# A change to a kernel

A Trainium2 kernel in raw Bass. Each change is traced through the code before it is run; then its result is given, and at the end why.

## The inputs

From the reference program:

~~~python
kernel_name = 'mk_early_fusion_d1_tok_img768_r4_62c36d'
~~~

The reference program's inputs, by name, type and shape:

~~~text
x: float32 [4, 32, 128, 128]
txt: float32 [4, 128, 192]
L0_tok_conv_w: float32 [128, 32, 8, 8]
L0_tok_conv_b: float32 [128]
L0_tok_ln1_g: float32 [2, 128]
L0_tok_ln1_b: float32 [2, 128]
L0_tok_qkv_w: float32 [2, 128, 1536]
L0_tok_out_w: float32 [2, 512, 128]
L0_tok_out_b: float32 [2, 128]
L0_tok_ln2_g: float32 [2, 128]
L0_tok_ln2_b: float32 [2, 128]
L0_tok_ff1_w: float32 [2, 128, 512]
L0_tok_ff1_b: float32 [2, 512]
L0_tok_ff2_w: float32 [2, 512, 128]
L0_tok_ff2_b: float32 [2, 128]
L0_tok_lnf_g: float32 [128]
L0_tok_lnf_b: float32 [128]
L0_tok_head_w: float32 [128, 192]
L0_tok_head_b: float32 [192]
L0_attn_g: float32 [512, 512]
L0_attn_attention_mask: float32 [1, 512]
L0_attn_Wq: float32 [192, 192]
L0_attn_bq: float32 [192]
L0_attn_Wv: float32 [192, 192]
L0_attn_bv: float32 [192]
L0_ffn_norm_scale: float32 [192]
L0_ffn_gate_w: float32 [16, 192]
L0_ffn_gate_b: float32 [16]
L0_ffn_mlp1_w: float32 [16, 768, 192]
L0_ffn_mlp1_b: float32 [16, 768]
L0_ffn_mlp2_w: float32 [16, 192, 384]
L0_ffn_mlp2_b: float32 [16, 192]
~~~

## The kernel

This version passes the check below. Parts that the changes do not touch are left out, as marked.

~~~python
import concourse.bass as bass
from concourse import mybir
from contextlib import ExitStack
import math
P = 128
NB, NPIX, D, KT = 4, 256, 128, 16
NT_IMG = NB * NPIX // P
LAYERS, INNER, HD, MLP = 2, 512, 64, 512
NPAIR = INNER // P
C, NH, DH = 192, 12, 16
NT = 12
KEYB = 12
QS = 1536
CB = C - P
QG = 4
QW = QS // QG
STK = 52
STKW = 64
ROW2 = 64
E, TOPK, FF = 16, 4, 384
# ... lines 21 to 25 left out
COMB = C + CB
# ... lines 27 to 32 left out
LANE = [("conv", 0)]
for _l in range(LAYERS):
    LANE += [(_s, _l) for _s in ("T", "A", "Q", "B", "K", "W", "C", "T", "D1", "D2")]
# ... lines 36 to 54 stand in the diff
    ALU, ACT, AX = mybir.AluOpType, mybir.ActivationFunctionType, mybir.AxisListType
    ctx = ExitStack()
    with ctx:
        def sb(name, shape, dt=f32):
            return ctx.enter_context(nc.sbuf_tensor(name, shape, dt))
# ... lines 60 to 64 left out
        big = sb("big", [P, E * 2 * 768 + E * 3 * C])
        at = [0]
        def carve(n):
            at[0] += n
            return big[:, at[0] - n:at[0]]
        patch_sb = [carve(KT * NPIX).rearrange("p (k n) -> p k n", k=KT) for _ in range(NB)]
        convw_sb = carve(KT * D).rearrange("p (k d) -> p k d", k=KT)
        qkvw_sb = carve(LAYERS * 3 * INNER).rearrange("p (l n) -> p l n", l=LAYERS)
# ... lines 73 to 78 stand in the diff
        image_sb = [big[:, b * KT * NPIX:(b + 1) * KT * NPIX].rearrange("p (i n) -> p i n", i=4) for b in range(NB)]
        q_tok, v_tok = [[image_sb[t // 2][:, i, (t % 2) * INNER:(t % 2 + 1) * INNER] for t in range(NT_IMG)]
                        for i in range(2)]
        kT, qT = [[image_sb[b][:, i, :].rearrange("p (h n) -> p h n", h=NPAIR) for b in range(NB)] for i in (2, 3)]
        at[0] = 0
        v_perm = carve(NT * C).rearrange("p (t c) -> p t c", t=NT)
        w2_sb = carve(E * 3 * C)
        w1_tile = [carve(W1C) for _ in range(NW)]
        w1_t = [t[:, 0:768] for t in w1_tile]
        w1_h = [t[:, 768:W1C] for t in w1_tile]
        at[0] = NB * KT * NPIX
# ... lines 90 to 95 left out
        mid = sb("mid", [P, 8448 + NH * STKW])
# ... lines 97 to 99 left out
        vhead = [mid[:, 5 * QS + i * KEYB * 32:5 * QS + (i + 1) * KEYB * 32]
# ... lines 101 to 107 left out
        x_res = mid[:, 0:1024].rearrange("p (t d) -> p t d", t=NT_IMG)
        x_nrm = mid[:, 1024:2048].rearrange("p (t d) -> p t d", t=NT_IMG)
        ctx_bd = mid[:, 2048:4096].rearrange("p (b k d) -> p b k d", b=NB, k=NPAIR)
# ... lines 111 to 119 stand in the diff
        ej, sj, rowj, tmpj = [mid[:, 64 + i:65 + i] for i in range(4)]
        plan_cols = mid[:, 72:74]
        combT = mid[0:E, 2560:2560 + NT * P]
        b2_sb = mid[0:E, 8560:8560 + C]
        edges = mid[:, 8512:8512 + NT]
        w_all = mid[:, 6720:6720 + MT]
        tok_all = mid[:, 6784:6784 + MT]
        tok_idx = [mid[:, 6848 + i:6849 + i].bitcast(u32) for i in range(NW)]
        xtT = [mid[:, 384 + i * 256:640 + i * 256] for i in range(2)]
        glu = [mid[:, 896 + i * FF:1280 + i * FF] for i in range(2)]
        lin = [mid[:, 1664 + i * FF:2048 + i * FF] for i in range(2)]
# ... lines 131 to 138 left out
        h_res = sb("h_res", [P, NT, C])
        qv = sb("qv", [P, NT, 2 * C])
        cols_sb = sb("cols_sb", [P, 18])
        ident = sb("ident", [P, P])
# ... lines 143 to 147 left out
        gateb_sb = sb("gateb_sb", [CB + 1, E])
        nscale_sb = sb("nscale_sb", [P, C])
        iota_e = sb("iota_e", [P, E])
        token_no = sb("token_no", [P, NT])
        bucket0 = sb("bucket0", [P, E])
# ... lines 153 to 162 stand in the diff
        ss = sb("ss", [P, NH])
        nrm = sb("nrm", [P, NH])
        nrmc = sb("nrmc", [P, NH])
# ... lines 166 to 174 left out
        ln = sb("ln", [P, C])
# ... lines 176 to 181 left out
        tT = sb("tT", [P, 2 * P])
# ... lines 183 to 198 left out
        patch_in = [None, None] + [sem(f"patch_in{b}") for b in range(2, NB)]
# ... lines 200 to 202 left out
        consts_ready = sem("consts_ready")
        pool_step = sem("pool_step")
        dve_step = sem("dve_step")
        acc_ready, acc_taken = sem("acc_ready"), sem("acc_taken")
        act_ready, act_taken = sem("act_ready"), sem("act_taken")
# ... lines 208 to 212 left out
        mv_ready, rstd_ready = sem("mv_ready"), sem("rstd_ready")
# ... lines 214 to 223 left out
        lmv_ready, lrstd_ready = sem("lmv_ready"), sem("lrstd_ready")
# ... lines 225 to 244 left out
        NCONST = 17
        def head_base(n):
            return 4 * n - 6 if not isinstance(n, int) or n >= 2 else 1
        def held_wait(eng, s, value):
            if not isinstance(value, int):
                value = eng.snap(value)
                eng.wait_ge(consts_ready, NCONST)
# ... lines 252 to 265 left out
        def _(sp):
            for k in range(0, KT, KT // 4):
                ks = slice(k, k + KT // 4)
                sp.dma_start(convw_sb[:, ks, :], conv_w[:, ks, :]).then_inc(convw_in[k * 4 // KT], 16)
                sp.dma_start(patch_sb[0][:, ks, :], patches[0][:, ks, :]).then_inc(patch0_in[k * 4 // KT], 16)
            sp.dma_start(rows_sb, rows[:, 0:5 * D].broadcast_to([P, 5 * D])).then_inc(rows_in, 16)
            for k in range(0, KT, KT // 4):
                ks = slice(k, k + KT // 4)
                sp.dma_start(patch_sb[1][:, ks, :], patches[1][:, ks, :]).then_inc(patch1_in[k * 4 // KT], 16)
            for dst, src, s in ((cols_sb[:], cols, cols_in), (qkvw_sb, qkv_w, qkvw_in),
# ... lines 276 to 279 left out
                sp.dma_start(dst, src).then_inc(s, 16)
            for dst, src in ((wqva_sb, wqv_a), (wqvb_sb, wqv_b), (gatea_sb[:], gate_a), (gateb_sb[:], gate_b),
                             (nscale_sb[:], nscale.broadcast_to([P, C]))):
                sp.dma_start(dst, src).then_inc(small_in, 16)
            for b in range(NB):
                sp.dma_start(h_res[:, 3 * b + 2, :], txt[b]).then_inc(small_in, 16)
            sp.wait_ge(pool_step, 1)
            sp.dma_start(xs[SPARE:SPARE + NSPARE * P, :].rearrange("(t p) c -> p t c", p=P),
                         zero_rows[:].unsqueeze(1).broadcast_to([P, NSPARE, RW])).then_inc(spare_zero, 16)
            sp.dma_start(odd_sum.rearrange("(t p) c -> p t c", p=P),
                         zero_rows[:, 0:C].unsqueeze(1).broadcast_to([P, NT + 1, C])).then_inc(zero_sums, 16)
            sp.wait_ge(spare_zero, 16)
            for e in range(E):
                sp.dma_start(xs[e * BUCKET:(e + 1) * BUCKET, :].rearrange("(a b) c -> a (b c)", a=P),
                             xs[SPARE:SPARE + BUCKET, :].rearrange("(a b) c -> a (b c)", a=P)).then_inc(buckets_zero, 16)
            def stacks(n, par):
                sp.wait_ge(stack_ready, n + 1)
                if n >= 2:
                    sp.wait_ge(scores_ready, (n - 1) * KEYB)
                sp.dma_start_transpose(out=keysT[par].rearrange("c (h n) -> c h n", n=P), in_=key_flat).then_inc(stack_in, 16)
# ... lines 300 to 308 stand in the diff
                    sp.wait_ge(acc_taken, weights_read)
                    stacks(0, 0)
# ... lines 311 to 317 stand in the diff
                    for image in {None: (), NB - 1: (NB - 2, NB - 1), NB - 2: ()}.get(b, (b,)):
                        sp.wait_ge(v_out, 16 * sent)
                        ps_ = slice(image * (P // NB), (image + 1) * (P // NB))
                        sp.dma_start(v_perm[ps_], v_dram.rearrange("(t h) c -> t h c", h=NH)[ps_]).then_inc(v_in, 16)
            sp.wait_ge(v_in, 16 * NB)
            cat, wide = [t.rearrange(f"{a} c -> p e c", **k) for t, a, k in
                         ((w1_cat, "(e p)", dict(p=P)), (w1_a.rearrange("p (e c) -> e p c", e=E), "e p", {}))]
            narrow = w1_b[0:CB, :].rearrange("p (e c) -> p e c", e=E)
            pieces = [(w2_sb[:, k * (E // 2) * 3 * C:(k + 1) * (E // 2) * 3 * C],
                       w2[:, k * (E // 2) * 3 * C:(k + 1) * (E // 2) * 3 * C], w_in) for k in range(2)]
            pieces += [(cat[:, e:e + 4, 0:768], wide[:, e:e + 4, :], w1_joined) for e in range(0, E, 4)]
# ... lines 329 to 334 stand in the diff
                    dst, src, s = pieces[n - 2]
                    sp.dma_start(dst, src).then_inc(s, 16)
            sp.wait_ge(w1_joined, 16 * 6)
            sp.wait_ge(plan_ready, 1)
            def load_weights(j, q):
                if not isinstance(j, int) or j >= NW:
                    sp.wait_ge(h_done, j * 2 - (2 * NW - 2))
                row = sp.value_load(exrow_i[0:1, bass.ds(j, 1)], min_val=0, max_val=(E - 1) * P)
                sp.dma_start(w1_tile[q], w1_cat[bass.ds(row, P), :]).then_inc(w1_in[q], 16)
            def load_rows(j, q):
                if not isinstance(j, int) or j >= NW:
                    sp.wait_ge(x_read, j - (NW - 1))
                    sp.wait_ge(x_copied, j - (NW - 1))
                row = sp.value_load(row_i[0:1, bass.ds(j, 1)], min_val=0, max_val=SPARE + (NSPARE - 1) * P)
                sp.dma_start(xt[q], xs[bass.ds(row, P), :]).then_inc(x_in[q], 16)
            load_weights(0, 0)
            for k in range(2):
                sp.wait_ge(rows_out[k], 16 * (TOPK * NT // 2 + 1))
# ... lines 353 to 364 left out
        def _(pool):
            step = Chain(pool, pool_step)
            nc.gpsimd.memset(ident[:], 0.0).then_inc(consts_ready, 1)
            nc.gpsimd.memset(ones[:], 1.0).then_inc(consts_ready, 1)
            nc.gpsimd.memset(ones16[:], 1.0).then_inc(consts_ready, 1)
            pool.wait_ge(consts_ready, 3)
            nc.gpsimd.affine_select(out=ident[:], in_=ident[:], compare_op=ALU.not_equal, fill=1.0, base=0,
                                    pattern=[[-1, P]], channel_multiplier=1).then_inc(consts_ready, 1)
            nc.gpsimd.affine_select(out=tri[:], in_=ones16[:], compare_op=ALU.is_gt, fill=0.0, base=0,
                                    pattern=[[1, P]], channel_multiplier=-1).then_inc(consts_ready, 1)
            nc.gpsimd.memset(zero_rows[:], 0.0).then_inc(consts_ready, 1)
            nc.gpsimd.memset(phalf[:], 0.5).then_inc(consts_ready, 1)
            nc.gpsimd.memset(nhalf[:], -0.5).then_inc(consts_ready, 1)
            nc.gpsimd.memset(mid[:, 2048:4096], 0.0).then_inc(consts_ready, 1)
            nc.gpsimd.memset(seen[:], 0.0).then_inc(consts_ready, 1)
            nc.gpsimd.memset(euler[:], math.e).then_inc(consts_ready, 1)
# ... lines 381 to 387 stand in the diff
            step(nc.gpsimd.iota(zero_rows[:, TOKEN:RW].bitcast(u32), pattern=[[0, 1]], base=DUMP, channel_multiplier=1))
            for k in range(2):
                pool.dma_start(out[DUMP + k * CB:DUMP + (k + 1) * CB, :],
                               zero_rows[k * CB:(k + 1) * CB, 0:C]).then_inc(rows_out[k], 16)
            t_norm, before_attention = {}, [True] * NB
# ... lines 393 to 411 stand in the diff
                if stage == "T" and l < LAYERS:
                    pool.wait_ge(y_ready, t_norm[b])
                    off = D * (1 + l) if before_attention[b] else D * (3 + l)
                    before_attention[b] = not before_attention[b]
                    x = x_res[:, 2 * b:2 * b + 2, :]
                    nc.gpsimd.tensor_tensor(x, x, rows_sb[:, off:off + D].unsqueeze(1).broadcast_to([P, 2, D]),
                                            ALU.add).then_inc(xbias_ready, 1)
                if stage == "Q":
                    for t in (2 * b, 2 * b + 1):
                        qs += 1
                        pool.wait_ge(qrec_ready, qs)
                        v = q_tok[t].rearrange("p (h d) -> p h d", h=8)
                        nc.gpsimd.tensor_tensor(v, v, qrec[:, t, :].unsqueeze(2).broadcast_to([P, 8, HD]),
                                                ALU.mult).then_inc(qnorm_ready, 1)
                if stage in NORMS:
                    ln_rstd(norms, 2)
# ... lines 428 to 433 stand in the diff
            def head_v(n, r):
                nc.gpsimd.tensor_copy(vhead[r][:, :, 0:DH], v_perm[:, :, bass.ds(n * DH, DH)]).then_inc(vhead_ready, 1)
            def route(r):
                pool.wait_ge(onrm_ready, r + 1)
                hr = h_res[:, bass.ds(r, 1), :].rearrange("p a c -> p (a c)")
# ... lines 439 to 446 stand in the diff
            def base_add(r):
                hr = h_res[:, bass.ds(r, 1), :].rearrange("p a c -> p (a c)")
                nc.gpsimd.tensor_tensor(hr, hr, ln[:], ALU.add).then_inc(base_ready, 1)
            def weights(r):
                held_wait(pool, gd_ready, r + 1)
                nc.gpsimd.tensor_tensor(wexp[:], euler[:], gd[:], ALU.pow).then_inc(wexp_ready, 1)
# ... lines 453 to 470 left out
            pool.wait_ge(v_in, 16 * NB)
# ... lines 472 to 498 left out
            def expert(j, r, before=None):
# ... lines 500 to 505 left out
                nc.gpsimd.tensor_tensor(actv[r], prod[r], sig[r], ALU.mult).then_inc(actv_ready, 1)
            def add_rows(j, q, before):
# ... lines 508 to 511 left out
                nc.gpsimd.indirect_dma_start(
                    sums[r], bass.IndirectOffsetOnAxis(ap=tok_idx[q], axis=0), yt[q], None,
                    compute_op=ALU.add).then_inc(y_out[r], 16)
# ... lines 515 to 535 left out
            pool.dma_start(out[0:DUMP, :].rearrange("(a b) c -> a (b c)", b=6),
                           odd_sum[0:DUMP, :].rearrange("(a b) c -> a (b c)", b=6),
                           max_dma_last_dim=4608, accum_op=ALU.add).then_inc(sums_joined, 16)
            pool.wait_ge(sums_joined, 16)
        @block.tensor
        def _(pe):
            acc, acts, kts = [0], [0], [0]
            def acc_job():
                if acc[0] >= 2:
                    pe.wait_ge(acc_taken, acc[0] - 1)
                acc[0] += 1
                return bank((acc[0] - 1) % 2)
            def act_job():
                if acts[0] >= 2:
                    pe.wait_ge(act_taken, acts[0] - 1)
                acts[0] += 1
                return bank(2 + (acts[0] - 1) % 2)
# ... lines 553 to 560 stand in the diff
                    tile = [acc_job()[:, 0:D] for s in range(2)]
                    for k in range(KT):
                        if k * 4 % KT == 0:
                            pe.wait_ge(convw_in[k * 4 // KT], 16)
                            pe.wait_ge((patch0_in, patch1_in)[b][k * 4 // KT], 16)
                        for s in range(2):
                            last = nc.tensor.matmul(tile[s], patch_sb[b][:, k, s * P:s * P + P], convw_sb[:, k, :],
                                                    start=(k == 0), stop=(k == KT - 1))
                            if k == KT - 1:
                                last.then_inc(acc_ready, 1)
                if stage == "conv" and b >= 2:
                    pe.wait_ge(patch_in[b], 16)
                    for s in range(2):
# ... lines 574 to 577 left out
                        last.then_inc(acc_ready, 1)
                if stage == "T":
                    pe.wait_ge(y_ready, norm_of[b])
# ... lines 581 to 583 left out
                    last.then_inc(act_ready, 1)
                    t_job[b] = acts[0]
                if stage == "A":
                    if b == 0 and l == 0:
                        pe.wait_ge(qkvw_in, 16)
                    pe.wait_ge(act_taken, t_job[b])
                    for hp in range(2):
                        if kts[0] >= 2:
                            pe.wait_ge(kt_taken, kts[0] - 1)
# ... lines 593 to 601 left out
                    for t in mine:
                        o = act_job()
                        nc.tensor.matmul(o, yT[:, t * P:(t + 1) * P], qkvw_sb[:, l, 2 * INNER:3 * INNER],
                                         start=True, stop=True).then_inc(act_ready, 1)
                        o = acc_job()
                        nc.tensor.matmul(o, yT[:, t * P:(t + 1) * P], qkvw_sb[:, l, 0:INNER],
                                         start=True, stop=True).then_inc(acc_ready, 1)
                    v_job[b] = acts[0]
                if stage == "B":
                    pe.wait_ge(kt_taken, kt_of[b])
                    for t in mine:
                        if trks:
                            pe.wait_ge(trk_taken, trks)
                        if ctxws:
                            pe.wait_ge(ctxw_taken, ctxws)
# ... lines 617 to 631 left out
                if stage == "W":
                    pe.wait_ge(tokw_in, 16 * 4)
                    pe.wait_ge(acc_taken, ctx_job[b])
                    pe.wait_ge(trk_taken, trks)
                    if ctxws:
                        pe.wait_ge(ctxw_taken, ctxws)
# ... lines 638 to 643 left out
                if stage == "K":
                    pe.wait_ge(trk_taken, trk_of[b])
                    pe.wait_ge(act_taken, v_job[b])
# ... lines 647 to 651 left out
                    last.then_inc(acc_ready, 1)
                    ctx_job[b] = acc[0]
                if stage == "C":
                    pe.wait_ge(ctxw_taken, ctxw_of[b])
                    pe.wait_ge(trq_taken, trq_of[b])
                    for s in range(2):
# ... lines 658 to 661 left out
                        last.then_inc(acc_ready, 1)
                if stage == "D1":
                    pe.wait_ge(act_taken, t_job[b])
                    for hp in range(2):
# ... lines 666 to 670 left out
                        last.then_inc(act_ready, 1)
                    hid_job[b] = acts[0]
                if stage == "D2":
                    pe.wait_ge(act_taken, hid_job[b])
                    for t in mine:
                        o = acc_job()[:, 0:D]
# ... lines 677 to 679 left out
                        last.then_inc(acc_ready, 1)
                if stage == "H":
                    pe.wait_ge(act_taken, t_job[b])
                    for t in mine:
                        o = acc_job()[:, 0:C]
                        nc.tensor.matmul(o, yT[:, t * P:(t + 1) * P], headw_sb, start=True, stop=True).then_inc(acc_ready, 1)
                if stage == "PT":
# ... lines 687 to 703 stand in the diff
            SETS = [ps[:, 0:QS], ps[:, QS:2 * QS]]
            oacc = bank(6)
            def scores(n_par, kb, s):
# ... lines 707 to 724 left out
            def out_transpose(r, job):
                pe.wait_ge(tr_taken, job)
# ... lines 727 to 730 left out
            def t_transpose(r, par, job):
                pe.wait_ge(tr_taken, job)
                pe.wait_ge(t_ready, r + 1)
                nc.tensor.transpose(b7[:, 0:P], t_row[par][:, 0:P], ident[:])
                nc.tensor.transpose(b7[0:CB, P:2 * P], t_row[par][:, P:C], ident[:]).then_inc(tr_ready, 1)
            def logits(job):
                pe.wait_ge(tr_taken, job)
                nc.tensor.matmul(b7[:, 0:E], tT[:, 0:P], gatea_sb[:], start=True, stop=False)
                nc.tensor.matmul(b7[:, 0:E], tT[0:CB + 1, P:2 * P], gateb_sb[:], start=False, stop=True).then_inc(tr_ready, 1)
            def ranks(r, job):
                pe.wait_ge(tr_taken, job)
# ... lines 742 to 744 left out
            def counts(job):
                pe.wait_ge(tr_taken, job)
                pe.wait_ge(slots_ready, NT)
                nc.tensor.matmul(b7[:, 0:E], ones16[:], seen[:], start=True, stop=True).then_inc(tr_ready, 1)
            def pe_head(n, par, old=True, last=False):
# ... lines 750 to 756 left out
                for kb in range(0, KEYB, 2):
# ... lines 758 to 776 left out
                    if last:
                        if kb == 0: out_transpose(n - 1, base + 1)
                        if kb == 4: ranks(n - 2, base + 3)
# ... lines 780 to 785 stand in the diff
            pe.wait_ge(b1_in, 16)
            pe.wait_ge(trk_taken, trks)
            pe.wait_ge(ctxw_taken, ctxws)
            nc.tensor.transpose(b7[:, 0:E * 6], b1_rows, ident[0:E * 6, 0:E * 6]).then_inc(tr_ready, 1)
# ... lines 790 to 833 left out
            def x_transpose(j, q, n_loaded):
# ... lines 835 to 837 left out
                nc.tensor.transpose(o[:, P:2 * P], xt[q][:, P:2 * P], ident[:]).then_inc(x_read, 1)
# ... lines 839 to 900 left out
        def _(act):
            acts = [0]
            def act_job():
                acts[0] += 1
# ... lines 905 to 911 stand in the diff
                    half[b] = i + 1
                    g, o = ((i % 2) * 4 + l, (i % 2) * 4 + 2 + l) if l < LAYERS else (8, 9)
                    src = act_job()
                    nc.scalar.activation(yT[:, b * NPIX:(b + 1) * NPIX], src[:, 0:NPIX], ACT.Identity,
                                         bias=cols_sb[:, o:o + 1], scale=cols_sb[:, g:g + 1]).then_inc(act_taken, 1)
                if stage == "A":
                    for hp in range(2):
                        act.wait_ge(kmax_ready, kts + 1)
                        for s in range(2):
                            h = 2 * hp + s
                            last = nc.scalar.activation(kT[b][:, h, :], bank(4 + kts % 2)[:, s * NPIX:(s + 1) * NPIX], ACT.Exp,
# ... lines 923 to 925 left out
                    for t in (2 * b, 2 * b + 1):
                        src = act_job()
                        nc.scalar.activation(v_tok[t], src, ACT.Identity).then_inc(act_taken, 1)
                    for s in range(2):
                        act.wait_ge(acc_taken, acc + s + 1)
                        nc.scalar.activation(q_tok[2 * b + s], q_tok[2 * b + s], ACT.Exp).then_inc(qexp_ready, 1)
                if stage == "B":
                    for t in (2 * b, 2 * b + 1):
                        trks += 1
                        act.wait_ge(trk_ready, trks)
                        nc.scalar.activation(k_tok[:, t, :], bank(7), ACT.Identity).then_inc(trk_taken, 1)
                if stage == "D1":
                    for hp in range(2):
                        src = act_job()
                        for s in range(2):
                            h = 2 * hp + s
                            last = nc.scalar.activation(mlp_hid[:, h, b * NPIX:(b + 1) * NPIX], src[:, s * NPIX:(s + 1) * NPIX],
                                                        ACT.Gelu, bias=cols_sb[:, 10 + 4 * l + h:11 + 4 * l + h])
# ... lines 944 to 951 stand in the diff
                for kb in range(KEYB):
                    act.wait_ge(scores_ready, n * KEYB + (kb + 1))
                    if not isinstance(n, int) or n * KEYB + kb >= 4:
# ... lines 955 to 958 left out
            def sums_copy(n):
                act.wait_ge(probs_used, n * KEYB)
                nc.scalar.activation(o_acc[:], bank(6)[:, 0:QW], ACT.Identity).then_inc(oacc_ready, 1)
# ... lines 962 to 965 left out
            for i, cols_ in enumerate((slice(0, (NT - 2) * P), slice((NT - 2) * P, NT * P))):
                act.wait_ge(combT_psum, i + 1)
                nc.scalar.activation(combT[:, cols_], ps[0:E, cols_], ACT.Identity).then_inc(combT_ready, 1)
            act.wait_ge(plan_ready, 1)
            def x_copy(j, q):
# ... lines 971 to 973 left out
                nc.scalar.activation(xtT[q % 2], o[:, 0:2 * P], ACT.Identity).then_inc(xT_ready, 1)
                nc.scalar.activation(w_all[:, bass.ds(j, 1)], xt[q][:, bass.ds(ex + COMB, 1)], ACT.Identity)
                nc.scalar.activation(tok_all[:, bass.ds(j, 1)], xt[q][:, TOKEN:RW].bitcast(u32),
                                     ACT.Identity).then_inc(x_copied, 1)
# ... lines 978 to 980 left out
            def y_tile(j, q, before=None):
# ... lines 982 to 985 left out
                nc.scalar.activation(yt[q], bank(5 + q % 2)[:, 0:C], ACT.Identity, scale=w_all[:, bass.ds(j, 1)]).then_inc(y_sb, 1)
                nc.scalar.activation(tok_idx[q], tok_all[:, bass.ds(j, 1)], ACT.Identity).then_inc(y_ready2, 1)
# ... lines 988 to 997 left out
            act.dma_start(out[0:DUMP, :].rearrange("(t p) c -> p t c", p=P), h_res[:]).then_inc(out_init, 16)
# ... lines 999 to 1014 left out
        def _(dve):
            step = Chain(dve, dve_step)
            acc, lns = [0], [0]
            def acc_job():
# ... lines 1019 to 1039 stand in the diff
                return ap.rearrange("p (h d) -> p h d", h=NH)
            def per_head(ap):
                return ap.unsqueeze(2).broadcast_to([P, NH, DH])
# ... lines 1043 to 1046 left out
            def prep_squares(n):
                qh = qv[:, bass.ds(n, 1), 0:C].rearrange("p a c -> p (a c)")
                step(nc.vector.tensor_tensor(sq[:], qh, qh, ALU.mult))
                nc.vector.reduce_sum(ss[:], heads(sq[:]), AX.X).then_inc(ss_ready, 1)
            def prep(n):
# ... lines 1052 to 1059 left out
                step(nc.vector.tensor_tensor(sq[:], qn[:], qn[:], ALU.mult))
                nc.vector.tensor_tensor(key_tok[:, :, 32:48], heads(qn[:]), key_tok[:, :, 0:16], ALU.subtract)
# ... lines 1062 to 1066 left out
                nc.vector.tensor_copy(pairs(qry_tok[:, :, 16:32]), halves(key_tok[:, :, 32:48]))
                step(nc.vector.tensor_tensor(key_tok[:, :, 49:50], aa[:].unsqueeze(2), key_tok[:, :, 48:49], ALU.subtract))
                nc.vector.tensor_copy(key_both[:, :, 1, 0:50], key_tok[:, :, 0:50])
# ... lines 1070 to 1077 stand in the diff
                    for t in mine:
                        src = acc_job()
                        nc.vector.tensor_tensor(x_res[:, t, :], src[:, 0:D], rows_sb[:, 0:D], ALU.add).then_inc(acc_taken, 1)
                    dve.wait_ge(acc_taken, acc[0])
                    image_norm(b)
                if stage == "T" and l < LAYERS:
                    biases += 1
                    bias_of[b] = biases
                if stage == "A":
                    for hp in range(2):
                        kts += 1
                        dve.wait_ge(kt_ready, kts)
# ... lines 1090 to 1093 left out
                    for t in mine:
                        src = acc_job().rearrange("p (h d) -> p h d", h=8)
                        step(nc.vector.reduce_max(qmax[:, t, :], src, AX.X))
                        nc.vector.tensor_tensor(q_tok[t].rearrange("p (h d) -> p h d", h=8), src,
                                                qmax[:, t, :].unsqueeze(2).broadcast_to([P, 8, HD]),
                                                ALU.subtract).then_inc(acc_taken, 1)
                if stage == "Q":
                    for t in mine:
                        qs += 1
                        dve.wait_ge(qexp_ready, qs)
                        step(nc.vector.reduce_sum(qsum[:, t, :], q_tok[t].rearrange("p (h d) -> p h d", h=8), AX.X))
                        nc.vector.reciprocal(qrec[:, t, :], qsum[:, t, :]).then_inc(qrec_ready, 1)
                if stage == "B":
                    for s in range(2):
                        trqs += 1
                        dve.wait_ge(trq_ready, trqs)
                        nc.vector.tensor_copy(qT[b][:, :, s * P:(s + 1) * P],
                                              bank(6).rearrange("p (h n) -> p h n", h=NPAIR)).then_inc(trq_taken, 1)
                if stage == "K":
                    src = acc_job().rearrange("p (h n) -> p h n", h=NPAIR)
                    nc.vector.tensor_copy(ctx_bd[0:HD, b, :, 0:HD], src[0:HD, :, 0:HD])
                    nc.vector.tensor_copy(ctx_bd[HD:P, b, :, HD:P], src[HD:P, :, HD:P]).then_inc(acc_taken, 1)
                    dve.wait_ge(kt_taken, kt_of[b])
                    step(nc.vector.reciprocal(krec[:, :, b:b + 1], ksum[:, :, b:b + 1]))
                    step(nc.vector.tensor_scalar(krec8[:, :, b:b + 1], krec[:, :, b:b + 1], HD ** -0.5, None, ALU.mult))
                if stage == "W":
                    ctxws += 1
                    dve.wait_ge(ctxw_ready, ctxws)
                    nc.vector.tensor_tensor(ctx_w[:, b, :, :], bank(7).rearrange("p (h n) -> p h n", h=NPAIR),
                                            krec8[:, :, b:b + 1].broadcast_to([P, NPAIR, D]),
                                            ALU.mult).then_inc(ctxw_taken, 1)
                if stage in ("C", "D2"):
                    dve.wait_ge(xbias_ready, bias_of[b])
                    for t in mine:
# ... lines 1128 to 1134 stand in the diff
                        src = acc_job()
                        nc.vector.tensor_tensor(h_res[:, t, :], src[:, 0:C], headb_sb, ALU.add).then_inc(acc_taken, 1)
                    dve.wait_ge(acc_taken, acc[0])
# ... lines 1138 to 1163 stand in the diff
            nc.vector.tensor_copy(b1_cols3[:, :, 0, :], b1_src[:, :, 0, :])
            nc.vector.tensor_scalar(b1_cols3[:, :, 1, :], b1_src[:, :, 1, :], 1.0, None, ALU.add).then_inc(tr_taken, 1)
            def output(r, job):
                dve.wait_ge(tr_ready, job + 1)
                src = b7[:, 0:QW].rearrange("p (c g d) -> p c g d", c=3, g=QG)
                step(nc.vector.reciprocal(o_rec[:].unsqueeze(3), src[:, :, :, 16:17]))
                dst = o_nrm[:].rearrange("p (g c d) -> p c g d", g=QG, c=3)
                nc.vector.tensor_tensor(dst, src[:, :, :, 0:DH], o_rec[:].unsqueeze(3).broadcast_to([P, 3, QG, DH]),
                                        ALU.mult).then_inc(onrm_ready, 1)
                nc.vector.tensor_copy(bank_mark[:], ones[:, 0:1]).then_inc(tr_taken, 1)
# ... lines 1174 to 1187 stand in the diff
                row = t_row[par]
                dve.wait_ge(rms_ready, r + 1)
                dve.wait_ge(rows_out[par], half * (16 * TOPK) + 16)
                nc.vector.scalar_tensor_tensor(row[:, 0:C], ln[:], rms[:], nscale_sb[:], ALU.mult,
                                               ALU.mult).then_inc(t_ready, 1)
                nc.vector.scalar_tensor_tensor(row[:, C:C + CB], ln[:, P:C], rms[:], nscale_sb[:, P:C], ALU.mult, ALU.mult)
                nc.vector.tensor_copy(row[:, TOKEN:RW].bitcast(u32), token_no[:, bass.ds(r, 1)])
            def tT_copy(job):
                dve.wait_ge(tr_ready, job + 1)
                nc.vector.tensor_copy(tT[:, 0:P], b7[:, 0:P])
                nc.vector.tensor_copy(tT[0:CB, P:2 * P], b7[0:CB, P:2 * P]).then_inc(tr_taken, 1)
            def choose(r, job):
                dve.wait_ge(tr_ready, job + 1)
                nc.vector.tensor_copy(logit[:], b7[:, 0:E]).then_inc(tr_taken, 1)
                held_wait(dve, tr_taken, job + 1)
                step(nc.vector.max(top8[:], logit[:]))
                nc.vector.tensor_scalar(gd[:], top8[:, 0:TOPK], top8[:, 0:1], None, ALU.subtract).then_inc(gd_ready, 1)
# ... lines 1205 to 1210 left out
            def place(r, par, job):
                dve.wait_ge(tr_ready, job + 1)
                nc.vector.tensor_tensor(slot_e[:], b7[:, 0:E], bucket0[:], ALU.add).then_inc(tr_taken, 1)
                dve.wait_ge(tr_taken, job + 1)
# ... lines 1215 to 1373 left out
~~~

## The check

Each version is built for the chip and then run in the instruction-level simulator with its race detector on. The run must end, and the outputs must be finite and agree with the reference within bounds. A version can fail by a data race, a semaphore race, a deadlock, NaN or inf, wrong values, a read of memory that it has not written, or a refusal by the build. The simulator fills memory that was never written with NaN and refuses most reads of bytes that still belong to an earlier tile.

## Change 1, to the kernel above

~~~diff
--- before.py
+++ after.py
@@ -36,19 +36,24 @@
 LANE += [("T", LAYERS), ("H", 0), ("PT", 0), ("PP", 0)]
 FIRST_LANE = LANE + [("S0", 0), ("S1", 0), ("S2", 0)]
 TEXT_LANE = [("N", 0), ("PT", 0), ("PP", 0)]
+CLOSE = [("PT", 0, 0), ("PP", 0, None), ("D2", 1, 3), ("H", 0, 1), ("T", LAYERS, 2), ("PP", 0, 0), ("T", LAYERS, 3),
+         ("PT", 0, 1), ("H", 0, 2), ("H", 0, 3), ("S0", 0, 0), ("PP", 0, 1), ("PT", 0, 2), ("PT", 0, 3),
+         ("S1", 0, 0), ("S2", 0, 0), ("PP", 0, 2), ("PP", 0, 3)]
 def schedule():
     lanes = [(len(LANE) - 5 + i, TEXT_LANE, None, (6 * i + 2, 6 * i + 5)) for i in range(2)]
     lanes += [(b, LANE if b else FIRST_LANE, b, (3 * b, 3 * b + 1)) for b in range(NB)]
     order = [(*lane[slot - start], b, tiles) for slot in range(len(LANE) + NB - 1)
              for start, lane, b, tiles in lanes if 0 <= slot - start < len(lane)]
     order[1:3] = [order[2], order[1]]
-    stages = [job[0] for job in order]
-    order.insert(stages.index("S1") + 1, order.pop(stages.index("S2")))
+    names = [job[:3] for job in order]
+    begin = names.index(("PP", 0, None), names.index(("PP", 0, None)) + 1)
+    named = dict(zip(names[begin:], order[begin:]))
+    order[begin:] = [named[name] for name in CLOSE]
     return order
 NORMS = ("conv", "C", "D2", "H", "N")
-ACC_JOBS = {"conv": 2, "A": 2, "K": 1, "C": 2, "D2": 2, "H": 2, "PP": 2}
-ACT_JOBS = {"T": 1, "A": 2, "D1": 2, "PT": 1}
-TOK_ACC = sum(ACC_JOBS.get(_s, 0) for _s, *_ in schedule())
+ACC_JOBS = {"conv": 2, "A": 2, "K": 1, "C": 2, "D2": 2, "H": 2}
+ACT_JOBS = {"T": 1, "A": 2, "D1": 2, "PT": 1, "PP": 2}
+TOK_ACC, TOK_ACT = [sum(_jobs.get(_s, 0) for _s, *_ in schedule()) for _jobs in (ACC_JOBS, ACT_JOBS)]
 def fusion_kernel(nc, patches, conv_w, cols, rows, qkv_w, out_w, ff1_w, ff2_w, head_w, txt,
                   wqv_a, wqv_b, gate_a, gate_b, nscale, w1_a, w1_b, w2, b2, out, xs):
     f32, f16, i32, u32 = mybir.dt.float32, mybir.dt.float16, mybir.dt.int32, mybir.dt.uint32
@@ -73,6 +78,7 @@
         outw_sb = carve(LAYERS * NPAIR * D).rearrange("p (l k d) -> p l k d", l=LAYERS, k=NPAIR)
         ff1w_sb = carve(LAYERS * MLP).rearrange("p (l n) -> p l n", l=LAYERS)
         ff2w_sb = carve(LAYERS * 4 * D).rearrange("p (l k d) -> p l k d", l=LAYERS, k=4)
+        hnT_more = big[:, at[0]:at[0] + 2 * NPIX]
         k_tok = carve(NT_IMG * INNER).rearrange("p (t n) -> p t n", t=NT_IMG)
         mlp_hid = carve(4 * NT_IMG * P).rearrange("p (h n) -> p h n", h=4)
         yT = carve(NT_IMG * P)
@@ -111,9 +117,9 @@
         ctx_w = mid[:, 4096:6144].rearrange("p (b k d) -> p b k d", b=NB, k=NPAIR)
         wqva_sb = mid[:, 6144:6528]
         wqvb_sb = mid[0:CB + 1, 6528:6912]
-        hnT_both = mid[:, 6912:7424].rearrange("p (s n) -> p s n", s=2)
-        hnT = [hnT_both[:, s, :] for s in range(2)]
-        h_nrm = [mid[:, 7424 + 192 * i:7616 + 192 * i] for i in range(2)]
+        hnT_both = [t.rearrange("p (s n) -> p s n", s=2) for t in (mid[:, 6912:7424], hnT_more)]
+        hnT = [[both[:, s, :] for s in range(2)] for both in hnT_both]
+        h_nrm = [[mid[:, base + 192 * i:base + 192 + 192 * i] for i in range(2)] for base in (7424, 8752)]
         rows_sb = mid[:, 7808:7808 + 5 * D]
         done_e, done_t = [mid[:, E * i:E * (i + 1)] for i in range(2)]
         over = mid[:, 128:128 + E * NT].rearrange("p (e t) -> p e t", e=E)
@@ -153,10 +159,8 @@
         euler = sb("euler", [P, TOPK])
         phalf = sb("phalf", [P, NT])
         nhalf = sb("nhalf", [P, NT])
-        stat = sb("stat", [P, 2, 6])
-        mv = sb("mv", [P, 2, 2])
-        vps = sb("vps", [P, 2])
-        rstd = sb("rstd", [P, 2])
+        stat, mv = [[sb(f"{name}{i}", [P, 2, n]) for i in range(2)] for name, n in (("stat", 6), ("mv", 2))]
+        vps, rstd = [[sb(f"{name}{i}", [P, 2]) for i in range(2)] for name in ("vps", "rstd")]
         sq = sb("sq", [P, C])
         qn = sb("qn", [P, C])
         cnt, tiles_e, ends = [qn[:, 16 * i:16 * i + 16] for i in range(3)]
@@ -300,9 +304,10 @@
                 sp.dma_start_transpose(out=qrysT[par][:, 0:8 * P].rearrange("c (j n) -> c j n", n=P),
                                        in_=qry_flat).then_inc(stack_in, 16)
             v_rows = v_dram.rearrange("(t p) c -> p t c", p=P)
-            jobs = sent = 0
+            jobs = acts = sent = 0
             for stage, _, b, tiles in schedule():
                 jobs += ACC_JOBS.get(stage, 0)
+                acts += ACT_JOBS.get(stage, 0)
                 if stage == "C":
                     weights_read = jobs
                 if stage == "S2":
@@ -311,7 +316,7 @@
                     sp.dma_start(b1_rows, w1_b[CB:CB + 1, :].rearrange("o (k c) -> (o k) c", c=P)).then_inc(b1_in, 16)
                     sp.dma_start(b2_sb, b2).then_inc(b2_in, 16)
                 if stage == "PP":
-                    sp.wait_ge(acc_taken, jobs)
+                    sp.wait_ge(act_taken, acts)
                     for t in tiles:
                         sp.dma_start(v_rows[:, t, :], qv[:, t, C:2 * C]).then_inc(v_out, 16)
                         sent += 1
@@ -329,6 +334,7 @@
             pieces += [(cat[HROW * half:HROW * half + CB, :, 768:W1C], narrow[:, :, half * FF:(half + 1) * FF], w1_joined)
                        for half in range(2)]
             sp.wait_ge(acc_taken, TOK_ACC)
+            sp.wait_ge(act_taken, TOK_ACT)
             for n in range(1, NT):
                 stacks(n, n % 2)
                 if 2 <= n < 2 + len(pieces):
@@ -381,7 +387,7 @@
             for dst, pat, per_partition in ((iota_e, [[1, E]], 0), (bucket0, [[BUCKET, E]], 0), (token_no, [[P, NT]], 1)):
                 nc.gpsimd.iota(dst[:], pattern=pat, base=0, channel_multiplier=per_partition,
                                allow_small_or_imprecise_dtypes=True).then_inc(consts_ready, 1)
-            for i, dst in enumerate((hnT[0], hnT[1], tT)):
+            for i, dst in enumerate((*hnT[0], tT)):
                 pool.wait_ge(consts_ready, NCONST - 3 + i)
                 nc.gpsimd.memset(dst[CB:CB + 1, P:2 * P], 1.0).then_inc(consts_ready, 1)
             pool.wait_ge(consts_ready, NCONST)
@@ -393,19 +399,29 @@
             pool.wait_ge(rows_in, 16)
             def ln_rstd(i, n):
                 pool.wait_ge(mv_ready, i + 1)
-                step(nc.gpsimd.tensor_scalar(vps[:, 0:n], mv[:, 0:n, 1], 1e-5, None, ALU.add))
-                nc.gpsimd.tensor_tensor(rstd[:, 0:n], vps[:, 0:n], nhalf[:, 0:n], ALU.pow).then_inc(rstd_ready, 1)
+                v, m, r = vps[i % 2], mv[i % 2], rstd[i % 2]
+                step(nc.gpsimd.tensor_scalar(v[:, 0:n], m[:, 0:n, 1], 1e-5, None, ALU.add))
+                nc.gpsimd.tensor_tensor(r[:, 0:n], v[:, 0:n], nhalf[:, 0:n], ALU.pow).then_inc(rstd_ready, 1)
             def norm_root(n):
                 pool.wait_ge(ss_ready, n + 1)
                 nc.gpsimd.tensor_tensor(nrm[:], ss[:], phalf[:, 0:NH], ALU.pow).then_inc(nrm_ready, 1)
-            norms, qs = 0, 0
-            for stage, l, b, _ in schedule():
-                if stage == "S0":
+            norms, qs, jobs = 0, 0, 0
+            for stage, l, b, tiles in schedule():
+                jobs += ACC_JOBS.get(stage, 0)
+                if stage == "K":
+                    ctx_jobs = jobs
+                if stage == "PT" and tiles[0] == 2:
+                    pool.wait_ge(acc_taken, ctx_jobs)
                     nc.gpsimd.memset(key_both[:, :, :, 50:52], -0.5).then_inc(consts_ready, 1)
                     nc.gpsimd.memset(key_both[:, :, :, STK:STKW], 0.0).then_inc(consts_ready, 1)
                     nc.gpsimd.memset(qry_tok[:, :, STK:STKW], 0.0).then_inc(consts_ready, 1)
                     nc.gpsimd.memset(qry_more[:, :, STK:P], 0.0).then_inc(consts_ready, 1)
                     nc.gpsimd.memset(qry_tok[:, :, 48:50], -0.5).then_inc(consts_ready, 1)
+                    for i, t in enumerate(hnT[1]):
+                        pool.wait_ge(consts_ready, NCONST + 5 + i)
+                        nc.gpsimd.memset(t[CB:CB + 1, P:2 * P], 1.0).then_inc(consts_ready, 1)
+                    pool.wait_ge(consts_ready, NCONST + 7)
+                if stage == "S0":
                     norm_root(0)
                 if stage == "S1":
                     norm_root(1)
@@ -428,6 +444,7 @@
                     norms += 1
                     t_norm[b] = norms
             pool.wait_ge(acc_taken, TOK_ACC)
+            pool.wait_ge(act_taken, TOK_ACT)
             for r in range(2):
                 step(nc.gpsimd.memset(vhead[r][:, :, 16:32], 0.0))
                 step(nc.gpsimd.memset(vhead[r][:, :, 16:17], 1.0))
@@ -439,8 +456,8 @@
                 nc.gpsimd.tensor_tensor(hr, hr, o_nrm[:], ALU.add).then_inc(h_ready, 1)
             def route2(r):
                 held_wait(pool, lmv_ready, r + 1)
-                step(nc.gpsimd.tensor_scalar(vps[:, 0:1], mv[:, 0, 1:2], 1e-5, None, ALU.add))
-                nc.gpsimd.tensor_tensor(rstd[:, 0:1], vps[:, 0:1], nhalf[:, 0:1], ALU.pow).then_inc(lrstd_ready, 1)
+                step(nc.gpsimd.tensor_scalar(vps[0][:, 0:1], mv[0][:, 0, 1:2], 1e-5, None, ALU.add))
+                nc.gpsimd.tensor_tensor(rstd[0][:, 0:1], vps[0][:, 0:1], nhalf[:, 0:1], ALU.pow).then_inc(lrstd_ready, 1)
                 held_wait(pool, ms_ready, r + 1)
                 step(nc.gpsimd.tensor_scalar(mse[:], ms[:], 1.0 / C, 1e-5, ALU.mult, ALU.add))
                 nc.gpsimd.tensor_tensor(rms[:], mse[:], nhalf[:, 0:1], ALU.pow).then_inc(rms_ready, 1)
@@ -553,8 +570,8 @@
             b7 = bank(7)
             pe.wait_ge(consts_ready, NCONST)
             trks, trqs, ctxws = 0, 0, 0
-            norms, qs = 0, 0
-            norm_of, t_job, kt_of, v_job, trk_of, trq_of, ctx_job, ctxw_of, hid_job, pt_of = ({} for _ in range(10))
+            norms, qs, pts = 0, 0, 0
+            norm_of, t_job, kt_of, v_job, trk_of, trq_of, ctx_job, ctxw_of, hid_job, pt_of, half_of = ({} for _ in range(11))
             for stage, l, b, tiles in schedule():
                 mine = (2 * b, 2 * b + 1) if b is not None else ()
                 if stage == "conv" and b < 2:
@@ -687,17 +704,20 @@
                     pe.wait_ge(y_ready, norm_of[tiles])
                     o = act_job()
                     for s in range(2):
-                        nc.tensor.transpose(o[:, s * 256:s * 256 + P], h_nrm[s][:, 0:P], ident[:])
-                        last = nc.tensor.transpose(o[0:CB, s * 256 + P:s * 256 + 2 * P], h_nrm[s][:, P:C], ident[:])
+                        h = h_nrm[pts % 2][s]
+                        nc.tensor.transpose(o[:, s * 256:s * 256 + P], h[:, 0:P], ident[:])
+                        last = nc.tensor.transpose(o[0:CB, s * 256 + P:s * 256 + 2 * P], h[:, P:C], ident[:])
                     last.then_inc(act_ready, 1)
-                    pt_of[tiles] = acts[0]
+                    pt_of[tiles], half_of[tiles] = acts[0], pts % 2
+                    pts += 1
                 if stage == "PP":
                     pe.wait_ge(small_in, 16 * 9)
+                    pe.wait_ge(consts_ready, NCONST + 7)
                     pe.wait_ge(act_taken, pt_of[tiles])
                     for s in range(2):
-                        o = acc_job()[:, 0:2 * C]
-                        nc.tensor.matmul(o, hnT[s][:, 0:P], wqva_sb, start=True, stop=False)
-                        nc.tensor.matmul(o, hnT[s][0:CB + 1, P:2 * P], wqvb_sb, start=False, stop=True).then_inc(acc_ready, 1)
+                        o, h = act_job()[:, 0:2 * C], hnT[half_of[tiles]][s]
+                        nc.tensor.matmul(o, h[:, 0:P], wqva_sb, start=True, stop=False)
+                        nc.tensor.matmul(o, h[0:CB + 1, P:2 * P], wqvb_sb, start=False, stop=True).then_inc(act_ready, 1)
                 if stage in NORMS:
                     norms += 1
                     norm_of[b] = norm_of[tiles] = norms
@@ -780,6 +800,7 @@
                     elif old and not first:
                         if kb == 4: ranks(n - 2, base + 2)
             pe.wait_ge(acc_taken, TOK_ACC)
+            pe.wait_ge(act_taken, TOK_ACT)
             pe.wait_ge(stack_in, 32)
             scores(0, 0, None)
             scores(0, 1, None)
@@ -905,7 +926,7 @@
                 act.wait_ge(act_ready, acts[0])
                 return bank(2 + (acts[0] - 1) % 2)
             act.wait_ge(cols_in, 16)
-            kts, trks, acc, half = 0, 0, 0, {}
+            kts, trks, acc, pts, half = 0, 0, 0, 0, {}
             for stage, l, b, tiles in schedule():
                 if stage == "T":
                     i = half.get(b, 0)
@@ -944,8 +965,14 @@
                         last.then_inc(act_taken, 1)
                 if stage == "PT":
                     src = act_job().rearrange("p (s n) -> p s n", s=2)
-                    nc.scalar.activation(hnT_both[:, :, 0:P], src[:, :, 0:P], ACT.Identity)
-                    nc.scalar.activation(hnT_both[0:CB, :, P:2 * P], src[0:CB, :, P:2 * P], ACT.Identity).then_inc(act_taken, 1)
+                    both = hnT_both[pts % 2]
+                    pts += 1
+                    nc.scalar.activation(both[:, :, 0:P], src[:, :, 0:P], ACT.Identity)
+                    nc.scalar.activation(both[0:CB, :, P:2 * P], src[0:CB, :, P:2 * P], ACT.Identity).then_inc(act_taken, 1)
+                if stage == "PP":
+                    for t in tiles:
+                        src = act_job()
+                        nc.scalar.activation(qv[:, t, :], src[:, 0:2 * C], ACT.Identity).then_inc(act_taken, 1)
                 acc += ACC_JOBS.get(stage, 0)
             SETS = [ps[:, 0:QS], ps[:, QS:2 * QS]]
             def act_head(n):
@@ -1019,21 +1046,30 @@
                 acc[0] += 1
                 dve.wait_ge(acc_ready, acc[0])
                 return bank((acc[0] - 1) % 2)
-            def layer_norm(srcs, dsts):
-                n = len(srcs)
+            def norm_stats2(srcs):
+                st, m = stat[lns[0] % 2], mv[lns[0] % 2]
                 for s, x in enumerate(srcs):
-                    step(nc.vector.bn_stats(stat[:, s, :], x))
-                for s in range(n):
-                    last = nc.vector.bn_aggr(mv[:, s, :], stat[:, s, :])
+                    step(nc.vector.bn_stats(st[:, s, :], x))
+                for s in range(2):
+                    last = nc.vector.bn_aggr(m[:, s, :], st[:, s, :])
                 last.then_inc(mv_ready, 1)
                 lns[0] += 1
-                dve.wait_ge(rstd_ready, lns[0])
-                dve.wait_ge(mv_ready, lns[0])
+            def norm_apply(i, srcs, dsts):
+                m, r = mv[i % 2], rstd[i % 2]
+                dve.wait_ge(rstd_ready, i + 1)
+                dve.wait_ge(mv_ready, i + 1)
                 for s, (x, y) in enumerate(zip(srcs, dsts)):
-                    last = nc.vector.tensor_scalar(y, x, mv[:, s, 0:1], rstd[:, s:s + 1], ALU.subtract, ALU.mult)
+                    last = nc.vector.tensor_scalar(y, x, m[:, s, 0:1], r[:, s:s + 1], ALU.subtract, ALU.mult)
                 last.then_inc(y_ready, 1)
+            def image_rows(x, b):
+                return [x[:, 2 * b + s, :] for s in range(2)]
             def image_norm(b):
-                layer_norm([x_res[:, 2 * b + s, :] for s in range(2)], [x_nrm[:, 2 * b + s, :] for s in range(2)])
+                norm_stats2(image_rows(x_res, b))
+                norm_apply(lns[0] - 1, image_rows(x_res, b), image_rows(x_nrm, b))
+            def head_norm(count, tiles):
+                if count >= 2:
+                    dve.wait_ge(act_ready, pt_jobs[count - 2])
+                norm_apply(head_lns[count], [h_res[:, t, :] for t in tiles], h_nrm[count % 2])
             b7 = bank(7)
             b7h = bank(7).bitcast(f16)
             def heads(ap):
@@ -1070,8 +1106,8 @@
                 step(nc.vector.tensor_copy(pairs(qry_tok[:, :, 50:52]), halves(key_tok[:, :, 48:50])))
                 nc.vector.tensor_copy(qry_more[:, :, 0:STK], qry_late).then_inc(stack_ready, 1)
             dve.wait_ge(rows_in, 16)
-            kts, qs, trqs, ctxws, biases, acts, pt_job = 0, 0, 0, 0, 0, 0, 0
-            kt_of, bias_of = {}, {}
+            kts, qs, trqs, ctxws, biases, acts, rest = 0, 0, 0, 0, 0, 0, None
+            kt_of, bias_of, pt_jobs, head_lns = {}, {}, [], []
             for stage, l, b, tiles in schedule():
                 mine = (2 * b, 2 * b + 1) if b is not None else ()
                 if stage == "conv":
@@ -1128,7 +1164,11 @@
                         src = acc_job()
                         nc.vector.tensor_tensor(x_res[:, t, :], src[:, 0:D], x_res[:, t, :], ALU.add).then_inc(acc_taken, 1)
                     dve.wait_ge(acc_taken, acc[0])
-                    image_norm(b)
+                    if (stage, l, b) == ("D2", LAYERS - 1, NB - 1):
+                        norm_stats2(image_rows(x_res, b))
+                        late_norm = lns[0] - 1
+                    else:
+                        image_norm(b)
                 if stage == "H":
                     dve.wait_ge(headb_in, 16)
                     for t in tiles:
@@ -1138,26 +1178,31 @@
                 if stage == "N":
                     dve.wait_ge(small_in, 16 * 9)
                 if stage in ("H", "N"):
-                    if pt_job:
-                        dve.wait_ge(act_ready, pt_job)
-                    layer_norm([h_res[:, t, :] for t in tiles], h_nrm)
+                    norm_stats2([h_res[:, t, :] for t in tiles])
+                    head_lns.append(lns[0] - 1)
+                    if stage == "N":
+                        head_norm(len(head_lns) - 1, tiles)
+                    if (stage, b) == ("H", 1):
+                        norm_apply(late_norm, image_rows(x_res, NB - 1), image_rows(x_nrm, NB - 1))
+                    if (stage, b) == ("H", 3):
+                        head_norm(len(head_lns) - 2, rest)
+                    rest = tiles
                 acts += ACT_JOBS.get(stage, 0)
                 if stage == "PT":
-                    pt_job = acts
-                if stage == "PP":
-                    for t in tiles:
-                        src = acc_job()
-                        nc.vector.tensor_copy(qv[:, t, :], src[:, 0:2 * C]).then_inc(acc_taken, 1)
+                    if b in (0, 1, 3):
+                        head_norm(len(head_lns) - 1, tiles)
+                    pt_jobs.append(acts)
                 if stage == "S0":
-                    dve.wait_ge(acc_taken, acc[0])
+                    dve.wait_ge(act_taken, acts)
                     prep_squares(0)
                 if stage == "S1":
-                    dve.wait_ge(consts_ready, NCONST + 5)
+                    dve.wait_ge(consts_ready, NCONST + 7)
                     prep(0)
                     prep_squares(1)
             prep(1)
-            assert acc[0] == TOK_ACC, acc[0]
-            dve.wait_ge(acc_taken, acc[0])
+            assert (acc[0], acts) == (TOK_ACC, TOK_ACT), (acc[0], acts)
+            dve.wait_ge(acc_taken, TOK_ACC)
+            dve.wait_ge(act_taken, TOK_ACT)
             dve.wait_ge(tr_ready, 1)
             b1_cols3 = b1_cols.rearrange("p (e h c) -> p e h c", h=2, c=3)
             b1_src = b7[:, 0:E * 6].rearrange("p (e h c) -> p e h c", h=2, c=3)
@@ -1174,14 +1219,14 @@
             def norm_stats(r, par):
                 hr = h_res[:, bass.ds(r, 1), :].rearrange("p a c -> p (a c)")
                 dve.wait_ge(h_ready, r + 1)
-                step(nc.vector.bn_stats(stat[:, 0, :], hr))
+                step(nc.vector.bn_stats(stat[0][:, 0, :], hr))
                 nc.vector.memset(bank_mark[:], 0.0)
-                nc.vector.bn_aggr(mv[:, 0, :], stat[:, 0, :]).then_inc(lmv_ready, 1)
+                nc.vector.bn_aggr(mv[0][:, 0, :], stat[0][:, 0, :]).then_inc(lmv_ready, 1)
             def norm_square(r, par):
                 hr = h_res[:, bass.ds(r, 1), :].rearrange("p a c -> p (a c)")
                 dve.wait_ge(lrstd_ready, r + 1)
                 dve.wait_ge(lmv_ready, r + 1)
-                step(nc.vector.tensor_scalar(ln[:], hr, mv[:, 0, 0:1], rstd[:, 0:1], ALU.subtract, ALU.mult))
+                step(nc.vector.tensor_scalar(ln[:], hr, mv[0][:, 0, 0:1], rstd[0][:, 0:1], ALU.subtract, ALU.mult))
                 step(nc.vector.tensor_tensor(sq[:], ln[:], ln[:], ALU.mult))
                 nc.vector.reduce_sum(ms[:], sq[:], AX.X).then_inc(ms_ready, 1)
             def norm_rows(r, par, half):
~~~

### Trace

1. Hunks in order.
 - `CLOSE`/`schedule()`: reorders every job from the second text `PP` onward. `PP` moves from `ACC_JOBS` to `ACT_JOBS`, and `TOK_ACT` is new.
 - `hnT_more`: 512 columns of `big` aliasing the start of `k_tok`.
 - `hnT_both`, `hnT`, `h_nrm`: two halves each, the second `h_nrm` at `mid` 8752.
 - `stat`, `mv`, `vps`, `rstd`: two sets each.
 - SP: `PP` waits on `act_taken`, plus a `TOK_ACT` wait.
 - Pool: `ln_rstd` by parity; the pad memsets move from `S0` to the first text `PT`; ones rows of `hnT[1]` are added.
 - PE: `PT`/`PP` by half; `PP` uses banks 2 and 3 and `act_ready`.
 - ACT: copies `PP` into `qv`.
 - DVE: `layer_norm` is split into `norm_stats2` and `norm_apply`, with applies deferred for `H` and for the last `D2`. Attention norms use set 0.

2. The schedule by hand. `LANE` has 25 entries: index 20 is layer 1's `D2`, 21 the last `T`, 22 `H`, 23 `PT`, 24 `PP`. Text lanes start at slots 20 and 21.
 - Slot 21: PT text0, N text1, T b0, D2 b1, D1 b2, T b3.
 - Slot 22: PP text0, PT text1, H b0, T b1, D2 b2, D1 b3.
 - Slot 23 opens with PP text1, which is `begin`.
 From there 4+1+4+4+3+2 = 18 jobs remain, and `CLOSE` names 18, each present once. The `named` lookup holds.

3. Are the `hnT` halves safe to reuse? The `PT` order is text0 (half 0), text1 (1), b0 (0), b1 (1), b2 (0), b3 (1). `PP` of text0 precedes PT b0, PP text1 precedes PT b1, PP b0 precedes PT b2, and PP b1 precedes PT b3. ACT's write for a `PT` waits on `act_ready` from PE transposes issued after the older `PP` matmuls. The Trainium skill states that matmuls start and complete in program order, so each overwrite follows the reads.

4. Does `hnT_more` collide with `k_tok`? It covers `big` 24576..25088, which is `k_tok` tile 0, read last by PE in `K`. Pool waits `acc_taken, ctx_jobs` (all eight `K` jobs) before its memset. ACT's copy waits on an `act_ready` from PE work later than those `K`s. The ones row is partition 64 and ACT writes partitions 0..63 there. `pe.wait_ge(consts_ready, NCONST + 7)` orders the matmul read after it: five pad memsets plus two rows make 7.

5. Where `key_both`, `qry_tok` and `qry_more` lie is left out; of `mid` 8448..9216 the print shows `b2_sb` and `edges`, and some lines that carve up `mid` are left out. Whether the earlier memsets or the second `h_nrm` collide there stays open.

6. Is the `mv` parity sound? Let X be the number of norms before H b0. Stats indices are H b0 = X, D2 b2 = X+1, D2 b3 = X+2, H b1 = X+3, H b2 = X+4, H b3 = X+5. Set X%2 is refilled by D2 b3 only after PT b0's apply of index X on DVE. H b1 fills the set of X+1, already applied, and the late apply of X+2 follows in that same stage. Two sets are enough.

7. `y_ready` now counts applies, while PE still numbers norms by stage: `norms += 1; norm_of[b] = norm_of[tiles] = norms`. Do the two orders agree? PE assigns H b0 = X+1, D2 b2 = X+2, D2 b3 = X+3, H b1 = X+4, H b2 = X+5, H b3 = X+6.
 DVE before H b0 applies everything at once, since conv, C and earlier D2 use `image_norm` and `N` calls `head_norm` directly. So `y_ready` stands at X there.
 - H b0: only `norm_stats2` and `head_lns.append`; no apply.
 - D2 b2: layer 1 but b is not 3, so `image_norm(b)` applies and `y_ready` becomes X+1.
 - PT b0: `if b in (0, 1, 3): head_norm(...)` applies H b0 and `y_ready` becomes X+2.
 - H b1: late apply of D2 b3, X+3.
 - PT b1: X+4. H b3: applies H b2, X+5. PT b3: X+6.
 The later entries match PE's numbers. The first two are swapped.

8. Consequence at PE's PT b0. Its wait is `pe.wait_ge(y_ready, norm_of[tiles])` with tiles (0, 1), that is X+1. D2 b2's apply, which wrote `x_nrm`, meets it. The transposes then read `h_nrm[0]` (pts = 2). DVE writes that buffer afterwards, in PT b0's `head_norm`, with `last.then_inc(y_ready, 1)` raising X+2.

9. Does another wait close it? PE's `act_job()` waits `act_taken` for an earlier ACT job, and ACT's jobs before that are T b1 and D1 b3, none of which depends on DVE's PT b0 apply. PE's D2 b2 feeds DVE but does not wait for that apply. No other wait appears in the printed PE `PT` branch. DVE's `act_ready >= pt_jobs[0]` only protects the text0 transposes. So the write of `h_nrm[0]` by DVE and its read by PE stand unordered, and PE may pass as soon as D2 b2's apply finishes, reading the text0 normalisation instead.

10. T b2 waits X+2, which follows D2 b2's apply too, so it is only late. T b3 waits X+3, correct.

11. Remaining: SP's `PP` wait `act_taken, acts` covers ACT's `qv` writes. DVE's `S0` wait covers PP b0, whose PT b0 apply came earlier on DVE. PT b1's apply also precedes `S0`, so no cycle shows. PSUM-to-SBUF ACT copies of 384 columns fit bank 2 or 3.

12. Weighing: the PT b0 wait is short by one on every schedule, so the unordered pair exists whatever the timing. Wrong values could follow from stale rows, but the detector should meet the unordered access to `h_nrm[0]` first. The forecast is a data race between DVE's deferred H b0 apply and PE's transposes.

Verdict before the run: it fails with a data race (chance of passing: 6 in 100).

### Result

The version failed with a data race.

~~~text
RaceCondition: Single-core race (core 0)
READ(mid) without proper synchronization with prior op WRITE(mid) which is DVE instruction #307, but this READ is only synchronized with DVE instructions through #306.
Prior Instruction I-5410 : DVE TensorScalarPtr wait:S[mv_ready]>=21 out=[dt.float32@mid_set+7424:[[9216, 128], [1, 192]]] in=[dt.float32@h_res_set:[[2304, 128], [1, 192]], dt.float32@mv0_set:[[4, 128], [1, 1]], dt.float32@rstd0_set:[[2, 128], [1, 1]]] op0=AluOpType.subtract reverse0=False op1=AluOpType.mult reverse1=False apply_transpose=False is_tensor_scalar_addr=False is_scalar_tensor_tensor=False is_tensor_tensor_scan=False negate_second_output=False 
Current Instruction I-2147 :  PE Matmult wait:S[act_taken]>=53 out=[dt.float32@ps_set+1024:[[4096, 128], [1, 128]]] in=[dt.float32@ident_set:[[128, 128], [1, 128]], dt.float32@mid_set+7424:[[9216, 128], [1, 128]]] start_tensor_calc=True stop_tensor_calc=True is_transpose=True tile_size=(128, 128) tile_position=(0, 0) 
~~~

## Why change 1 failed

Another version passed the same check. Against the failing version:

~~~diff
--- before.py
+++ after.py
@@ -1180,7 +1180,7 @@
                 if stage in ("H", "N"):
                     norm_stats2([h_res[:, t, :] for t in tiles])
                     head_lns.append(lns[0] - 1)
-                    if stage == "N":
+                    if stage == "N" or b == 0:
                         head_norm(len(head_lns) - 1, tiles)
                     if (stage, b) == ("H", 1):
                         norm_apply(late_norm, image_rows(x_res, NB - 1), image_rows(x_nrm, NB - 1))
@@ -1189,7 +1189,7 @@
                     rest = tiles
                 acts += ACT_JOBS.get(stage, 0)
                 if stage == "PT":
-                    if b in (0, 1, 3):
+                    if b in (1, 3):
                         head_norm(len(head_lns) - 1, tiles)
                     pt_jobs.append(acts)
                 if stage == "S0":
~~~

The deciding rule is in the code: a wait on `y_ready` only says how many norms DVE has applied, while PE numbers norms by stage, so both must use one order. PE does `norm_of[b] = norm_of[tiles] = norms` at `H` of image 0, the 21st norm (4 conv, 8 `C`, 6 `D2`, 2 `N` before it), and at `D2` of image 2, the 22nd.

In the failing version DVE's `H` for image 0 runs `norm_stats2` only. `D2` of image 2 then calls `image_norm(b)` and makes `y_ready` 21. The `h_nrm[0]` rows follow at `PT`, under `if b in (0, 1, 3):`, and make it 22. PE's `PT` wait for 21 is met too early.

I-2147 also carries `act_taken>=53`, the job two before PE's 55th, which does not depend on that apply. I-5410 (`mv_ready>=21`, index 20, `mid` 7424) is that apply; DVE #306 is likely the last apply of `D2` of image 2.

The repair adds `or b == 0` at `H` and drops 0 from the `PT` tuple, so the 21st increment is `H` image 0's: a cure. A chip could be harmed: the Trainium skill's architecture overview says engines synchronise only through semaphores, so PE could transpose old text rows. Not run.

The trace in hindsight. The forecast was right. Steps 7 to 9 decided it: the swapped first two entries, the wait of X+1, and no other wait that closes it. Recounted, X is 20, so PE waits `y_ready` for 21 and the write brings 22; I-5410's `mv_ready>=21` agrees, and PE's 55th ACT job gives the message's `act_taken>=53`. The 18 jobs, the set parity and the seven memsets also hold. Step 5 left the `mid` columns open because lines were left out; the passing version keeps that placement and the check found no fault there. No second fault was named.

To carry over. When a change defers some increments of a counting semaphore, list the producer's new increment order beside the number each consumer waits for; equal totals do not show that a given count means the same buffer.
